# A change to a kernel

A Trainium2 kernel in raw Bass. Each change is traced through the code before it is run; then its result is given, and at the end why.

## The inputs

From the reference program:

~~~python
kernel_name = 'mk_gnn_preln_d4_gnn_r8_5c631a'
~~~

The reference program's inputs, by name, type and shape:

~~~text
x: float32 [12500, 64]
src: int32 [200000]
dst: int32 [200000]
edge_attr_64: float32 [200000, 64]
edge_weight: float32 [200000]
edge_weight_n2: float32 [200000]
L0_gnn_msg_W1: float32 [192, 64]
L0_gnn_msg_b1: float32 [64]
L0_gnn_msg_W2: float32 [64, 64]
L0_gnn_msg_b2: float32 [64]
L0_gnn_upd_W1: float32 [128, 64]
L0_gnn_upd_b1: float32 [64]
L0_gnn_upd_W2: float32 [64, 64]
L0_gnn_upd_b2: float32 [64]
L1_gnn_W: float32 [64, 64]
L1_gnn_b: float32 [64]
L1_gnn_deg_coeff: float32 [2]
L1_gnn_coeff_param: float32 [3]
L1_gnn_scale_param: float32 [1]
L2_gnn_W1_l: float32 [64, 64]
L2_gnn_b1_l: float32 [64]
L2_gnn_W1_r: float32 [64, 64]
L2_gnn_W2_l: float32 [64, 64]
L2_gnn_b2_l: float32 [64]
L2_gnn_W2_r: float32 [64, 64]
L3_gnn_attn_w: float32 [128, 1]
L3_gnn_lin_w: float32 [64, 128]
L3_gnn_lin_b: float32 [64]
~~~

## The kernel

This version passes the check below. Parts that the changes do not touch are left out, as marked.

~~~python
from contextlib import ExitStack
import concourse.bass as bass
from concourse import mybir
P = 128
D = 64
TPC = 8
CE = P * TPC
U = 8
LEAD = 4
HOTS = 4
KEPT = 2
KRING = 6
PE_TURNS = 4
EARLY = (2, 3)
GT = 10
# ... lines 16 to 20 left out
TG = 30
GE = P * TG
KF = 5
# ... lines 24 to 29 stand in the diff
BF16 = mybir.dt.bfloat16
ALU = mybir.AluOpType
ACT = mybir.ActivationFunctionType
AX = mybir.AxisListType.X
class Step:
    def __init__(self, sem):
        self.sem, self.before = sem, 0
    def at(self, g):
        return self.before + g + 1
def gnn_kernel(nc, a, out):
    N, E = a["x"].shape[0], a["src"].shape[0]
    def loop(eng, start, end):
        return nc.Fori(start, end, engines=bass.OrderedEngineSet([eng.engine]), hint_back_edge=True)
    C = -(-E // CE)
    NG = -(-(N + P) // (2 * P * GT)) * 2
    NT = NG * GT
    NPAD = NT * P
# ... lines 47 to 51 left out
    NGR = -(-E // GE)
# ... lines 53 to 55 left out
    with ExitStack() as ctx:
        def sb(name, shape, dt=F32):
            return ctx.enter_context(nc.sbuf_tensor(name, shape, dt))
        def sem(name):
            return ctx.enter_context(nc.semaphore(name))
# ... lines 61 to 64 left out
        att = dram("att", (NPAD, 3 * (D + 1)), BF16)
# ... lines 66 to 77 left out
        soft = dram("soft", (NPAD, D + 2))
        QUADS = C * KEPT // TPC
        kept_rows = dram("kept_rows", (C, P, KEPT * D))
        soft_dst = dram("soft_dst", (NPAD, 1))
        X = sb("X", [P, NT, D])
        acc = sb("acc", [P, NPAD])
# ... lines 84 to 89 left out
        ident = sb("ident", [P, P])
# ... lines 91 to 105 left out
        before_j = sb("before_j", [TG, TG], BF16)
        ones30 = sb("ones30", [TG, P], BF16)
        ident_b = sb("ident_b", [P, P], BF16)
# ... lines 109 to 128 stand in the diff
        ps = ctx.enter_context(nc.psum_tensor("ps", [P, 8, 512], F32))
# ... lines 130 to 135 stand in the diff
        def bc(v, shape):
            return v.broadcast_to(shape)
        ld = sem("loads")
        loads, index_loads = [], []
        ld_index, ld_weights, ld_groups, records_saved = sem("index_loads"), sem("weight_loads"), sem("group_loads"), sem("records_saved")
        def col(v):
            return v.rearrange("(a b) -> a b", b=1)
        def row(v):
            return v.rearrange("(a b) -> a b", a=1)
        def by_edge(v, lo, n):
            return v[lo:lo + n * CE].rearrange("(c p j) -> p c j", p=P, j=TPC)
        s_z = sem("zeroed")
        with nc.Block() as block:
            W1, U1 = a["L0_gnn_msg_W1"], a["L0_gnn_upd_W1"]
            loads += [
                (X[:, 0:FULL, :], a["x"][0:FULL * P].rearrange("(t p) d -> p t d", p=P)),
# ... lines 152 to 167 stand in the diff
            ]
            ints = acc[:, 0:2 * C * TPC].bitcast(I32).rearrange("p (k c j) -> p k c j", k=2, j=TPC)
            dsti = ints[:, 0]
            for t, v in ((srci, a["src"]), (dsti, a["dst"])):
                index_loads.append((t[:, 0:C - 1, :], by_edge(v, 0, C - 1)))
# ... lines 173 to 185 stand in the diff
                act.wait_ge(ld_weights, 16 * len(weight_loads))
            s_i = sem("iotas")
            @block.gpsimd
            def _(pool):
                pool.memset(ident[:], 0.0).then_inc(s_i, 1)
# ... lines 191 to 208 left out
                                   pattern=[[1, TG]], channel_multiplier=-1).then_inc(s_i, 1)
                pool.memset(select[:, TG - 1:TG], 1.0).then_inc(s_i, 1)
                pool.wait_ge(s_i, 15)
# ... lines 212 to 223 stand in the diff
                dve.memset(small[:, 1:2], 1.0).then_inc(s_z, 1)
                dve.memset(small[:, 8:9], -BIG).then_inc(s_z, 1)
                dve.memset(ones65[:], 1.0).then_inc(s_z, 1)
                dve.wait_ge(s_i, 6)
# ... lines 228 to 241 stand in the diff
            return ps[:, b, 0:n * SPAN].rearrange("p (t m) -> p t m", m=SPAN)[:, :, lo:hi]
        def each(v, n=GT):
            return v.rearrange("p (t o) -> p t o", o=1).broadcast_to([P, n, D])
        def one(v):
            return v.rearrange("p (t o) -> p t o", o=1)
        def node_rows(table, g):
# ... lines 248 to 253 stand in the diff
                for t in range(n):
                    lo = (t0 + t) * P
                    ins = pe.matmul(ps[:, place + b, t * SPAN:t * SPAN + m], lhsT[0:k, lo:lo + P], w, start=True, stop=True)
            return ins
        def phase(name, take, plan, rows, early=None, counting=None):
            with ExitStack() as scratch:
# ... lines 260 to 274 stand in the diff
                    if step not in used:
                        used.append(step)
                    ins.then_inc(steps[step].sem, 1)
                def after(eng, step, g, back=0):
                    if step not in steps:
                        steps[step] = Step(sem("node_" + step))
                    if not (isinstance(g, int) and g < back):
                        eng.wait_ge(steps[step].sem, steps[step].at(g - back))
                def rows_left(eng, k, s, turn):
                    if not (isinstance(turn, int) and turn < 2):
                        eng.wait_ge(out_sem[k][s], outs[k] + (turn - 1) * 16)
                def store(k):
                    table, buf, cols, step, _ = rows[k]
                    def f(sp, g, s, turn):
                        after(sp, step, g)
                        hold(sp)
                        with nc.allow_non_contiguous_dma("a column of scores"):
                            sp.dma_start(node_rows(table, g), group_of(T, g)[:, :, 0:cols] if buf == "T" else src_of[buf][s][:, :, 0:cols]).then_inc(out_sem[k][s], 16)
# ... lines 293 to 324 left out
                def v_soft(dve, g, s, turn):
# ... lines 326 to 338 left out
                    done(dve.scalar_tensor_tensor(group_of(X, g), tN[s][:], 0.0, group_of(X, g), ALU.max, ALU.add), "x")
                def v_xc(dve, g, s, turn):
                    if take not in (None, "prop"):
                        after(dve, "x", g)
                        hold(dve)
                    done(dve.tensor_reduce(st[s][:, 0, :], group_of(X, g), AX, ALU.add), "sum")
                    after(dve, "sum", g)
# ... lines 346 to 351 stand in the diff
                def v_h(dve, g, s, turn):
                    after(dve, "std", g)
                    done(dve.reciprocal(st[s][:, 4, :], st[s][:, 3, :]), "rstd")
                    after(dve, "rstd", g)
                    done(dve.scalar_tensor_tensor(hN[s][:, :, 0:D], xc[s][:], 0.0, each(st[s][:, 4, :]), ALU.max, ALU.mult), "h")
                def piece(g, k):
                    w = D + 1 if take == "msg" else D
# ... lines 359 to 368 left out
                    done(dve.tensor_tensor(piece(g, 2), rest[s][:], piece(g, 1), ALU.subtract), "pieces")
                def v_own(dve, g, s, turn):
# ... lines 371 to 391 stand in the diff
                def v_norm2(dve, g, s, turn):
                    after(dve, "wh_square", g)
                    done(dve.tensor_reduce(st[s][:, 5, :], xc[s][:], AX, ALU.add), "norm2")
                def v_scores(dve, g, s, turn):
                    v_own(dve, g, s, turn)
                    rows_left(dve, 1, s, turn)
                    hold(dve)
                    for b, t0, n in parts:
                        dve.tensor_copy(hN[s][:, t0:t0 + n, D + 1:D + 2], tiles_of(SECOND + b, n, D, D + 1))
                        dve.tensor_copy(tS[s][:, t0:t0 + n, :], tiles_of(SECOND + b, n, D + 1, D + 2))
                    done(dve.memset(hN[s][:, :, D:D + 1], 1.0), "row")
# ... lines 403 to 408 stand in the diff
                    if any(r[1] == "hN" for r in rows):
                        rows_left(act, 0, s, turn)
                    after(act, "turned", g, 2)
                    if take == "prop":
                        after(act, "rest", g, 2)
                    done(act.activation(hN[s][:, :, 0:D], xc[s][:], ACT.Square), "square")
# ... lines 415 to 418 left out
                def a_mid(act, g, s, turn):
                    after(act, "rest", g)
                    done(act.activation(piece(g, 1), rest[s][:], ACT.Copy), "mid")
                def a_std(act, g, s, turn):
                    after(act, "var", g)
                    done(act.activation(st[s][:, 3, :], st[s][:, 2, :], ACT.Sqrt, bias=small[:, 0:1], scale=1.0 / D), "std")
# ... lines 425 to 435 stand in the diff
                    for b, t0, n in parts:
                        ins = act.activation(rowsrc[s][:, t0:t0 + n, :], tiles_of(FIRST + b, n, 0, D), ACT.Copy)
# ... lines 438 to 442 left out
                def a_norm(act, g, s, turn):
                    after(act, "norm2", g)
                    done(act.activation(rN[s][:, :, D:D + 1], one(st[s][:, 5, :]), ACT.Sqrt), "row")
                def p_mean(pe, g, s, turn):
                    after(pe, "sums", g)
                    if take == "msg":
# ... lines 449 to 467 stand in the diff
                        after(pe, "zT", g)
# ... lines 469 to 493 stand in the diff
                def groups(eng, plan):
                    def iteration(i, k, hi):
# ... lines 496 to 509 left out
                def _(sp):
# ... lines 511 to 513 left out
                        groups(sp, sync_plan)
                    for k in range(len(rows)):
                        for s in range(2):
# ... lines 517 to 535 stand in the diff
                    def _(pool):
                        counting(pool)
                if take in ("prop", "sage1", "sage2"):
                    @block.gpsimd
                    def _(pool):
                        for g in range(NG):
                            nodes = slice(g * (GT * P), (g + 1) * (GT * P))
                            if take != "prop":
                                after(pool, "sums", g)
                            done(pool.memset(acc[0:TOP, nodes], 0.0), "zeroed")
                            if take == "sage2":
                                done(pool.memset(acc[TOP:TOP + 1, nodes], NEG), "no_max")
            for k in range(len(rows)):
# ... lines 549 to 555 stand in the diff
        s_const, n_const = sem("constant_columns"), [0]
        s_next = sem("next_bases")
        n_next = [0]
        def zero_records():
            half = REC0 + 3300
            with nc.Block() as block:
                @block.vector
                def _(dve):
                    dve.memset(acc[:, REC0:half], 0.0).then_inc(s_acc0, 1)
                @block.gpsimd
                def _(pool):
                    pool.memset(acc[:, half:REC1], 0.0).then_inc(s_acc0, 1)
                    pool.memset(acc[:, DST0:DST1], 0.0).then_inc(s_acc0, 1)
# ... lines 569 to 577 left out
        def edge_pass(name, stages, src_table, cols, bufs, programs, rows_user, oh_user="sums", win_user="pre",
                      last_stage="acc", win_table=None, wcols=0, wroom=0, edges=False, by_row=None, pe_turns=U, oht=F32, kept=0, paces=()):
            with ExitStack() as scope:
                S = {n: scope.enter_context(nc.semaphore(f"{name}_{n}")) for n in stages.split()}
                loaded = [scope.enter_context(nc.semaphore(f"{name}_loaded{k}")) for k in range(2)]
                row_in = [scope.enter_context(nc.semaphore(f"{name}_row{k}")) for k in range(2 if by_row is not None else 0)]
                kept_in = [scope.enter_context(nc.semaphore(f"{name}_kept{h}")) for h in range(U if kept else 0)]
                FETCHED = TPC - kept
                def buf(n, shape, dt=F32, k=2):
                    return [scope.enter_context(nc.sbuf_tensor(f"{name}_{n}{i}", shape, dt)) for i in range(k)]
# ... lines 588 to 608 left out
                with nc.Fori(0, rounds) as r:
# ... lines 610 to 650 left out
                    with nc.Block() as block:
                        if load_inc:
                            @block.sync
                            def _(sp):
                                def body(c, h, turn, last):
# ... lines 656 to 662 left out
                                    if edges:
                                        sp.wait_ge(S["edge_turned"], at(c, 2))
                                        hold(sp)
                                        lo = E - CE if last else c * CE
                                        rows = a["edge_attr_64"][bass.ds(lo, CE), :].rearrange("(p j) d -> p j d", j=TPC)
                                        sp.dma_start(B["edge"][b][:], rows).then_inc(loaded[b], 16)
                                def load_row(c, h, turn, last):
# ... lines 670 to 672 left out
                                    with nc.allow_non_contiguous_dma("a row for every partition"):
                                        sp.dma_start(B["row"][b][:], dst_rows[bass.ds(c, 1), :].broadcast_to([P, CE])).then_inc(row_in[b], 16)
# ... lines 675 to 718 left out
        def copy_indices(K, act, c, h, turn):
# ... lines 720 to 722 left out
            act.activation(B["idx"][h][:], cols_of(srci, c), ACT.Copy).then_inc(S["idx"], 1)
        def row_one_hot(K, dve, c, h, turn, user):
# ... lines 725 to 727 left out
            dve.tensor_scalar(B["OHT"][b][:].rearrange("p j n -> p (j n)"), B["row"][b][:], node_of[:, bass.ds(c, 1)], None, ALU.is_equal).then_inc(S["oht"], 1)
        def sum_by_node(K, pe, rows, m, c, h):
            S, B, at = K["S"], K["B"], K["at"]
            pe.wait_ge(S["acc"], at(c, 2))
            for j in range(TPC):
                ins = pe.matmul(ps[0:m, 6 + h % 2, 0:P], rows(j), B["OH"][h % HOTS][:, j, :], start=(j == 0), stop=(j == TPC - 1))
            ins.then_inc(S["sums"], 1)
        def add_sums(K, dve, m, c, h):
            S, at = K["S"], K["at"]
            first = dve.value_load(base_i[0:1, bass.ds(c, 1)], min_val=0, max_val=N)
            dve.wait_ge(S["sums"], at(c))
            dve.wait_ge(S["acc"], at(c, 1))
            w = acc[0:m, bass.ds(first, P)]
            dve.tensor_tensor(w, w, ps[0:m, 6 + h % 2, 0:P], ALU.add).then_inc(S["acc"], 1)
        def msg_dve_split(K, dve, c, h, turn):
            S, B, at, b = K["S"], K["B"], K["at"], h % 2
            hi, mid, lo = (B["winp"][b][:, k * D:(k + 1) * D] for k in range(3))
# ... lines 745 to 752 left out
            dve.tensor_tensor(lo, B["wrest"][b][:], mid, ALU.subtract).then_inc(S["wp_lo"], 1)
        def msg_dve(K, dve, c, h, turn):
            S, B, at, b = K["S"], K["B"], K["at"], h % 2
            dve.wait_ge(S["pre"], at(c))
            dve.wait_ge(S["sums"], at(c, 2))
            K["wait_gather"](dve, h, turn)
            dve.tensor_tensor(B["msg"][b][:, :, 0:D], ps[:, 4 + b, :].rearrange("p (j d) -> p j d", d=D), B["G"][h][:], ALU.add).then_inc(S["summed"], 1)
        def msg_dve_add(K, dve, c, h, turn):
            add_sums(K, dve, D + 1, c, h)
        def msg_act_prep(K, act, c, h, turn):
# ... lines 763 to 765 left out
            act.activation(B["edgeT"][b][:], banks(2)[:, 0:TPC // 2, :], ACT.Copy).then_inc(S["edgeT"], 1)
        def msg_act(K, act, c, h, turn):
            S, B, at, b = K["S"], K["B"], K["at"], h % 2
            act.wait_ge(S["summed"], at(c))
            act.activation(B["msg"][b][:, :, 0:D], B["msg"][b][:, :, 0:D], ACT.Relu).then_inc(S["msg"], 1)
# ... lines 771 to 791 left out
        def msg_pe_sum(K, pe, c, h, turn):
            S, B, at, b = K["S"], K["B"], K["at"], h % 2
            pe.wait_ge(S["msg"], at(c))
# ... lines 795 to 800 left out
        def in_acc(lo, dt=F32):
# ... lines 802 to 820 left out
        def group_setup():
            with ExitStack() as scope:
                def buf(n, shape, dt=F32):
                    return scope.enter_context(nc.sbuf_tensor("g_" + n, shape, dt))
                src_i, dst_i, ew, ew2, dst = g_src_i, g_dst_i, g_ew, g_ew2, g_dst
                src, blk, part, soft_p = (buf(n, [P, NGR, TG]) for n in ("src", "blk", "part", "softplus"))
                lo_hi, ends, lim = buf("lo_hi", [P, 2, NGR]), buf("ends", [NGR, 2]), buf("lim", [P, NT // 2])
                hi = buf("hi", [P, NGR])
                made, cut, turned, plus, weighed = (scope.enter_context(nc.semaphore("g_" + n)) for n in ("made", "cut", "turned", "plus", "weighed"))
                with nc.Block() as block:
# ... lines 831 to 838 left out
                    def _(dve):
# ... lines 840 to 843 left out
                        dve.tensor_copy(src[:], src_i).then_inc(made, 1)
# ... lines 845 to 927 left out
        def build_slots(name, groups, depth, final):
            with ExitStack() as scope:
# ... lines 930 to 934 left out
                def buf(n, shape, dt=F32, k=depth):
                    return [scope.enter_context(nc.sbuf_tensor(f"{name}_{n}{i}", shape, dt)) for i in range(k)]
# ... lines 937 to 1186 left out
        QS = -(-NGR // PC)
# ... lines 1188 to 1190 left out
        def att_slots():
            with ExitStack() as scope:
# ... lines 1193 to 1201 left out
                def place(i, s):
                    return i * 2 + s // QS, s % QS, i * (2 * QS) + s, min(PC, NGR - PC * (s % QS))
                with nc.Fori(0, rounds) as r:
                    with ExitStack() as inner:
                        def buf(n, shape, dt=F32, k=2):
                            return [inner.enter_context(nc.sbuf_tensor(f"att_{n}{i}", shape, dt)) for i in range(k)]
# ... lines 1208 to 1217 left out
                        far, own = buf("far", [P, 2, 3, W65], BF16), buf("own", [P, 2, NGR])
# ... lines 1219 to 1247 left out
                        def turned(k, m):
# ... lines 1249 to 1280 left out
                            dve.tensor_tensor(Vp[s % 4][:, 0:m, 2 * D:3 * D], V[s % 4][:, 0:m, :], Vp[s % 4][:, 0:m, D:2 * D], ALU.subtract).then_inc(S["lo"], 1)
# ... lines 1282 to 1331 left out
                        def pe_gather(pe, i, s):
# ... lines 1333 to 1340 left out
                            for c in range(m):
                                for f, bank in ((0, 0), (1, 2)):
                                    for half in range(2):
                                        rows_of = far[s // QS] if f == 0 else near[:, q * PC + c]
# ... lines 1345 to 1400 left out
        def slot_sums(name):
            with ExitStack() as scope:
# ... lines 1403 to 1410 left out
                def place(i, s):
# ... lines 1412 to 1417 left out
                with nc.Fori(0, rounds) as r:
                    with ExitStack() as inner:
                        def buf(n, shape, dt=F32, k=2):
                            return [inner.enter_context(nc.sbuf_tensor(f"{name}_{n}{i}", shape, dt)) for i in range(k)]
# ... lines 1422 to 1513 left out
                        def act_take(act, i, s):
# ... lines 1515 to 1517 left out
                            act.activation(G[s % RING][:, 0:m, :], ps[:, s % RING, 0:m * 3 * D].rearrange("p (c n) -> p c n", c=m), ACT.Copy).then_inc(S["taken"], 1)
# ... lines 1519 to 1541 left out
                        def pe_turn(pe, i, s):
# ... lines 1543 to 1551 left out
                            ins.then_inc(S["turned"], 1)
# ... lines 1553 to 1583 left out
        def soft_act_prep(K, act, c, h, turn):
# ... lines 1585 to 1587 left out
            act.activation(B["pen"][b][:], B["OHT"][b][:], ACT.Identity, bias=small[:, 8:9], scale=BIG).then_inc(S["pen"], 1)
# ... lines 1589 to 1599 left out
        def soft_pe_spread(K, pe, c, h, turn):
            S, B, at, b = K["S"], K["B"], K["at"], h % 2
            pe.wait_ge(S["lo"], at(c))
# ... lines 1603 to 1607 left out
        def soft_pe_peaks(K, pe, c, h, turn):
# ... lines 1609 to 1611 left out
            pe.matmul(ps[0:TOP + 1, 5, b * P:(b + 1) * P], B["win"][b][:, 1:2].broadcast_to([P, TOP + 1]), ident[:], start=True, stop=True).then_inc(S["peaks"], 1)
# ... lines 1613 to 1621 left out
        def soft_pe_ratio(K, pe, c, h, turn):
            S, B, at, b = K["S"], K["B"], K["at"], h % 2
            pe.wait_ge(S["ratio"], at(c))
            pe.wait_ge(S["acc"], at(c, 2))
            pe.matmul(ratios(b), ones65[:], B["ab"][b][:], start=True, stop=True).then_inc(S["rows"], 1)
        def soft_pe_sum(K, pe, c, h, turn):
            pe.wait_ge(K["S"]["msg"], K["at"](c))
            sum_by_node(K, pe, lambda j: K["B"]["msg"][h % 2][:, j, :], D + 1, c, h)
        def soft_dve_top(K, dve, c, h, turn):
# ... lines 1631 to 1642 left out
            hi, mid, lo = (B["parts"][b][:, 2 * k:2 * k + 2] for k in range(3))
# ... lines 1644 to 1651 left out
            dve.tensor_tensor(lo, q[:, 2:4], mid, ALU.subtract).then_inc(S["lo"], 1)
# ... lines 1653 to 1680 left out
        def soft_dve_msg(K, dve, c, h, turn):
            S, B, at, b = K["S"], K["B"], K["at"], h % 2
            dve.wait_ge(S["ex"], at(c))
            dve.wait_ge(S["sums"], at(c, 2))
            dve.tensor_tensor(B["msg"][b][:], B["G"][h][:, :, 0:D + 1], wide(B["e"][b][:, 4], D + 1), ALU.mult).then_inc(S["msg"], 1)
        def soft_dve_add(K, dve, c, h, turn):
# ... lines 1687 to 1690 left out
            dve.wait_ge(S["sums"], at(c))
            dve.wait_ge(S["acc"], at(c, 1))
# ... lines 1693 to 1698 left out
            dve.tensor_tensor(w, w, B["part"][b][:], ALU.add).then_inc(S["acc"], 1)
        two_banks = lambda b: ps[:, b:b + 2, :].rearrange("p b q -> p (b q)")
        def load_indices(sp):
            for dst, src in index_loads:
                sp.dma_start(dst, src).then_inc(ld_index, 16)
# ... lines 1704 to 1706 left out
        s_counted = sem("counted")
# ... lines 1708 to 1718 left out
        s_row_turn, s_row_cast, s_rows = sem("dst_rows_turned"), sem("dst_rows_cast"), sem("dst_rows_stored")
# ... lines 1720 to 1722 left out
        s_kept = sem("dst_kept")
        c_v, c_a, c_p = sem("setup_dve"), sem("setup_act"), sem("setup_pe")
        with nc.Block() as block:
# ... lines 1726 to 1743 left out
            def _(dve):
# ... lines 1745 to 1763 left out
                dve.memset(dstf[0:DUP, C - 1, :], -4.0 * P).then_inc(c_v, 1)
                dve.wait_ge(c_p, 1)
                for k in range(4):
# ... lines 1767 to 1773 stand in the diff
                    dst = (base_bc[:], hi_bc)[k // 2]
                    dve.tensor_copy(dst[:, (k % 2) * HALF:(k % 2 + 1) * HALF], ps[:, k, 0:HALF]).then_inc(c_v, 1)
                dve.tensor_copy(w_fold[:, 0:D], ps[0:D + 1, 7, 0:D]).then_inc(c_v, 1)
# ... lines 1777 to 1791 left out
            def _(act):
# ... lines 1793 to 1796 left out
                act.activation(coef[:, 7:8], coef[:, 7:8], ACT.Ln, bias=small[:, 1:2]).then_inc(c_a, 1)
                for k in range(4):
                    n = min(4, DT - 4 * k)
                    act.wait_ge(s_row_turn, k + 1)
                    act.activation(rows_made[:, 4 * k:4 * k + n, :], ps[:, k, 0:n * P].rearrange("p (k n) -> p k n", n=P), ACT.Copy).then_inc(s_row_cast, 1)
            @block.tensor
            def _(pe):
# ... lines 1804 to 1808 left out
                pe.transpose(ps[0:D, 6, 0:D], w_lin[:, D:2 * D], ident[0:D, 0:D]).then_inc(c_p, 1)
# ... lines 1810 to 1813 left out
                pe.matmul(ps[0:D + 1, 7, 0:D], w_msg2T[:], w_upd1[:], start=True, stop=True).then_inc(c_p, 1)
# ... lines 1815 to 1847 left out
        s_chunks, s_masked = sem("chunk_columns"), sem("chunks_masked")
        with nc.Block() as block:
# ... lines 1850 to 1855 left out
            def _(dve):
                dve.tensor_copy(chunk_iota[:], iota_f[:].rearrange("p (o n t) -> p o n t", o=1, t=1).broadcast_to([P, TPC // 2, P, 2])).then_inc(s_masked, 1)
# ... lines 1858 to 1875 left out
        again = sem("edge_columns_again")
# ... lines 1877 to 1880 left out
                sp.dma_start(srci[:].rearrange("p c j -> p (c j)"), src_kept[:]).then_inc(again, 16)
                sp.wait_ge(again, 32)
        phase("after_sage2", "sage2", {"v": [(1, "mean"), (2, "xc"), (2, "var"), (3, "scores"), (2, "h")],
                                       "a": [(0, "sums"), (2, "square"), (2, "std"), (2, "hT")],
                                       "p": [(1, "mean"), (3, "own"), (2, "turned")]},
              [(soft, "hN", D + 2, "row", 3), (soft_dst, "tS", 1, "row", 3)])
        edge_pass("soft", "drel oh idx oht pen scores top u peak hi rest mid lo joined peaks apart top_row less ratio rows spread e1 e2 e3 e4 ex msg scaled by part sums acc",
                  soft, D + 2,
                  [("msg", [P, TPC, D + 1], F32, 2), ("q", [P, 4], F32, 2), ("parts", [P, 6], BF16, 2), ("spread", [P, 2, TPC], F32, 2), ("e", [P, 5, TPC], F32, 2), ("apart", [1, P], F32, 2),
                   ("ab", [1, 2 * P], F32, 2), ("part", [D + 1, P], F32, 2), ("pen", [P, TPC, P], F32, 2), ("junk", [P, CE], F32, 1)],
                  {"dve": [(LEAD, one_hot), (LEAD + 4, soft_dve_add), (LEAD + 2, soft_dve_score), (LEAD, soft_dve_turned), (LEAD + 1, soft_dve_top), (LEAD + 2, soft_dve_row), (LEAD + 2, soft_dve_msg)],
                   "act": [(0, copy_indices), (LEAD + 2, soft_act_ex), (LEAD, soft_act_prep), (LEAD + 2, soft_act_ratio)],
                   "pe": [(LEAD + 2, soft_pe_spread), (LEAD + 2, soft_pe_peaks), (LEAD + 1, soft_pe_scores), (LEAD + 3, soft_pe_ratio), (LEAD + 3, soft_pe_sum)]},
                  rows_user="msg", win_user="peaks", win_table=soft_dst, wcols=1, wroom=1, by_row=0, oht=BF16, paces=(None, ("spread", U - 2), ("scores", U - 3), ("sums", U - 1)))
        edge_cols.close()
        phase("leave", "soft", {"v": [(1, "soft")], "a": [(0, "sums")], "p": [(1, "mean")]}, [])
        s_out = sem("out")
        with nc.Block() as block:
            @block.sync
            def _(sp):
                sp.dma_start(out[0:FULL * P].rearrange("(t p) d -> p t d", p=P), X[:, 0:FULL, :]).then_inc(s_out, 16)
                sp.dma_start(out[FULL * P:N], X[0:TAIL, FULL, :]).then_inc(s_out, 16)
# ... lines 1903 to 1918 left out
~~~

## The check

Each version is built for the chip and then run in the instruction-level simulator with its race detector on. The run must end, and the outputs must be finite and agree with the reference within bounds. A version can fail by a data race, a semaphore race, a deadlock, NaN or inf, wrong values, a read of memory that it has not written, or a refusal by the build. The simulator fills memory that was never written with NaN and refuses most reads of bytes that still belong to an earlier tile.

## Change 1, to the kernel above

~~~diff
--- before.py
+++ after.py
@@ -24,6 +24,7 @@
 PC = 7
 JP = TG // 2
 ROUND = 12582912.0
+SPAN = 66
 F32 = mybir.dt.float32
 I32 = mybir.dt.int32
 I16 = mybir.dt.int16
@@ -109,20 +110,17 @@
         iota256 = sb("iota256", [P, SB], BF16)
         iota_p1 = sb("iota_p1", [P, 2])
         ones65 = sb("ones65", [1, D + 1])
-        w_in = sb("w_in", [D + 1, 3 * D])
-        w_edge = sb("w_edge", [2 * D, 2 * D])
-        w_upd1 = sb("w_upd1", [D, D])
-        w_msg2 = sb("w_msg2", [D + 1, D])
-        w_msg2T = sb("w_msg2T", [D, D + 1])
+        PAIRED = "src dst upd upd2 att r1 r2 l1 l2 own".split()
+        PASSING, PASSING_BIAS = ("src", "dst", "upd"), ("dst", "upd", "upd2")
+        two = {n: sb("two_" + n, [2 * D, 2 * SPAN]) for n in PAIRED if n not in PASSING}
+        bias = {n: sb("bias_" + n, [P, D]) for n in ("att", "r1", "r2", "lin")}
+        for k, n in enumerate(PASSING):
+            two[n] = acc[:, NPAD - 2 * D - (k + 1) * 2 * SPAN:NPAD - 2 * D - k * 2 * SPAN]
+        for k, n in enumerate(PASSING_BIAS):
+            lo = NPAD - 2 * D - len(PASSING) * 2 * SPAN - (k + 1) * D
+            bias[n] = acc[:, lo:lo + D]
+        w_lin = acc[0:D, NPAD - 2 * D:NPAD]
         w_fold = sb("w_fold", [D + 1, D + 1])
-        w_upd2 = sb("w_upd2", [D + 1, D])
-        w_att = sb("w_att", [D + 1, D])
-        w_r1 = sb("w_r1", [D + 1, D])
-        w_l1 = sb("w_l1", [D, D])
-        w_r2 = sb("w_r2", [D + 1, D])
-        w_l2 = sb("w_l2", [D, D])
-        w_lin = sb("w_lin", [D, 2 * D])
-        w_own = sb("w_own", [D + 1, D + 2])
         w_hm = sb("w_hm", [D + 1, D + 1])
         coef = sb("coef", [P, 16])
         rdeg = sb("rdeg", [P, NT])
@@ -130,6 +128,10 @@
         edge_cols = ExitStack()
         dstf = edge_cols.enter_context(nc.sbuf_tensor("dstf", [P, C, TPC], F32))
         srci = edge_cols.enter_context(nc.sbuf_tensor("srci", [P, C, TPC], I32))
+        w_edge = edge_cols.enter_context(nc.sbuf_tensor("w_edge", [2 * D, 2 * D], F32))
+        w_upd1 = edge_cols.enter_context(nc.sbuf_tensor("w_upd1", [D, D], F32))
+        w_msg2 = edge_cols.enter_context(nc.sbuf_tensor("w_msg2", [D + 1, D], F32))
+        w_msg2T = edge_cols.enter_context(nc.sbuf_tensor("w_msg2T", [D, D + 1], F32))
         s_held = sem("held")
         def hold(eng):
             eng.sem_inc(s_held, 1)
@@ -152,16 +154,16 @@
                 (X[0:TAIL, FULL, :], a["x"][FULL * P:N]),
             ]
             weight_loads = [
-                (w_in[0:D, 0:D], W1[0:D]), (w_in[0:D, D:2 * D], W1[D:2 * D]), (w_edge[0:D, 0:D], W1[2 * D:3 * D]), (w_edge[D:2 * D, D:2 * D], W1[2 * D:3 * D]),
-                (w_in[0:D, 2 * D:3 * D], U1[D:2 * D]), (w_upd1[:], U1[0:D]),
-                (w_in[D:D + 1, D:2 * D], row(a["L0_gnn_msg_b1"])), (w_in[D:D + 1, 2 * D:3 * D], row(a["L0_gnn_upd_b1"])),
+                *[(two[n][h * D:(h + 1) * D, h * SPAN:h * SPAN + D], w) for h in range(2)
+                  for n, w in (("src", W1[0:D]), ("dst", W1[D:2 * D]), ("upd", U1[D:2 * D]))],
+                *[(bias[n][:], bc(row(a[b]), [P, D])) for n, b in (("dst", "L0_gnn_msg_b1"), ("upd", "L0_gnn_upd_b1"), ("upd2", "L0_gnn_upd_b2"))],
+                (w_edge[0:D, 0:D], W1[2 * D:3 * D]), (w_edge[D:2 * D, D:2 * D], W1[2 * D:3 * D]), (w_upd1[:], U1[0:D]),
                 (w_msg2[0:D], a["L0_gnn_msg_W2"]), (w_msg2[D:D + 1], row(a["L0_gnn_msg_b2"])),
-                (w_upd2[0:D], a["L0_gnn_upd_W2"]), (w_upd2[D:D + 1], row(a["L0_gnn_upd_b2"])),
-                (w_att[0:D], a["L1_gnn_W"]), (w_att[D:D + 1], row(a["L1_gnn_b"])),
-                (w_r1[0:D], a["L2_gnn_W1_r"]), (w_r1[D:D + 1], row(a["L2_gnn_b1_l"])), (w_l1[:], a["L2_gnn_W1_l"]),
-                (w_r2[0:D], a["L2_gnn_W2_r"]), (w_r2[D:D + 1], row(a["L2_gnn_b2_l"])), (w_l2[:], a["L2_gnn_W2_l"]),
-                (w_lin[:], a["L3_gnn_lin_w"]), (w_own[D:D + 1, 0:D], row(a["L3_gnn_lin_b"])),
-                (w_own[0:D, D:D + 1], a["L3_gnn_attn_w"][0:D]), (w_own[0:D, D + 1:D + 2], a["L3_gnn_attn_w"][D:2 * D]),
+                *[(two[n][h * D:(h + 1) * D, h * SPAN:h * SPAN + D], a[w]) for h in range(2)
+                  for n, w in (("upd2", "L0_gnn_upd_W2"), ("att", "L1_gnn_W"), ("r1", "L2_gnn_W1_r"), ("l1", "L2_gnn_W1_l"), ("r2", "L2_gnn_W2_r"), ("l2", "L2_gnn_W2_l"))],
+                *[(bias[n][:], bc(row(a[b]), [P, D])) for n, b in (("att", "L1_gnn_b"), ("r1", "L2_gnn_b1_l"), ("r2", "L2_gnn_b2_l"), ("lin", "L3_gnn_lin_b"))],
+                (w_lin[:], a["L3_gnn_lin_w"]),
+                *[(two["own"][h * D:(h + 1) * D, h * SPAN + D + k:h * SPAN + D + k + 1], a["L3_gnn_attn_w"][k * D:(k + 1) * D]) for h in range(2) for k in range(2)],
                 (coef[:, 0:2], bc(row(a["L1_gnn_deg_coeff"]), [P, 2])),
                 (coef[:, 2:5], bc(row(a["L1_gnn_coeff_param"]), [P, 3])),
                 (coef[:, 5:6], bc(row(a["L1_gnn_scale_param"]), [P, 1])),
@@ -173,13 +175,13 @@
                 index_loads.append((t[:, C - 1:C, :], by_edge(v, E - CE, 1)))
             @block.sync
             def _(sp):
-                sp.wait_ge(s_z, 4)
+                sp.wait_ge(s_z, 1)
                 for dst, src in loads:
                     sp.dma_start(dst, src).then_inc(ld, 16)
                 sp.wait_ge(ld, 16 * len(loads))
             @block.scalar
             def _(act):
-                act.wait_ge(s_z, 4)
+                act.wait_ge(s_z, len(PAIRED) + 2)
                 with nc.allow_non_contiguous_dma("columns of small weights"):
                     for dst, src in weight_loads:
                         act.dma_start(dst, src).then_inc(ld_weights, 16)
@@ -212,12 +214,12 @@
             @block.vector
             def _(dve):
                 dve.memset(X[:, FULL:NT, :], 0.0).then_inc(s_z, 1)
-                dve.memset(w_in[D:D + 1, 0:D], 0.0).then_inc(s_z, 1)
-                dve.memset(w_own[D:D + 1, D:D + 2], 0.0).then_inc(s_z, 1)
+                for n in PAIRED:
+                    dve.memset(two[n][:], 0.0).then_inc(s_z, 1)
                 dve.memset(w_edge[:], 0.0).then_inc(s_z, 1)
                 dve.memset(w_hm[:], 0.0).then_inc(s_z, 1)
                 dve.memset(w_fold[:, D:D + 1], 0.0).then_inc(s_z, 1)
-                dve.wait_ge(s_z, 6)
+                dve.wait_ge(s_z, len(PAIRED) + 4)
                 dve.memset(w_hm[D:D + 1, D:D + 1], 1.0).then_inc(s_z, 1)
                 dve.memset(w_fold[D:D + 1, D:D + 1], 1.0).then_inc(s_z, 1)
                 dve.memset(small[:, 0:1], 1.0e-5).then_inc(s_z, 1)
@@ -228,14 +230,13 @@
                 dve.tensor_copy(ident_b[:], ident[:]).then_inc(s_z, 1)
                 dve.memset(gstate[:], 0.0).then_inc(s_z, 1)
                 dve.memset(cmax[:], 0.0).then_inc(s_z, 1)
-                dve.wait_ge(s_z, 15)
+                dve.wait_ge(s_z, len(PAIRED) + 13)
         steps = {}
-        s_ones = sem("ones_row")
         out_sem = [[sem(f"rows_out{k}_{s}") for s in range(2)] for k in range(2)]
         outs = [0, 0]
         keepN = keep[:].rearrange("p (t d) -> p t d", d=D)
-        psT = ps[0:D, 0:3, :].rearrange("p b q -> p (b q)")
-        SPAN, PB = 66, 7
+        psT = ps[:, 0:2, :].rearrange("p b q -> p (b q)")
+        PB, GQ = 6, GT // 2
         parts = [(b, PB * b, min(PB, GT - PB * b)) for b in range(-(-GT // PB))]
         FIRST, SECOND = 3, 5
         def tiles_of(b, n, lo, hi):
@@ -248,6 +249,19 @@
             return table[bass.ds(g * (GT * P), GT * P), :].rearrange("(t p) d -> p t d", p=P)
         def group_of(t, g, t0=0, n=GT):
             return t[:, bass.ds(g * GT + t0, n), :]
+        def paired_products(pe, lhsT, n, m, place):
+            w = two[n][:].rearrange("k (h m) -> k h m", m=SPAN)[:, :, 0:m]
+            for q in range(GQ):
+                at = (2 * q % PB) * SPAN
+                to = ps[:, place + 2 * q // PB, at:at + 2 * SPAN].rearrange("p (h m) -> p h m", m=SPAN)[:, :, 0:m]
+                ins = pe.matmul(to, lhsT[:, q * P:(q + 1) * P], w, start=True, stop=True)
+            return ins
+        def turn_pairs(pe, rows_of):
+            for q in range(GQ):
+                ins = pe.transpose(psT[:, q * P:(q + 1) * P], rows_of(q), ident[:])
+            return ins
+        def wide_bias(n, tiles):
+            return bias[n][:].rearrange("p (o d) -> p o d", o=1).broadcast_to([P, tiles, D])
         def products(pe, lhsT, k, w, place):
             m = w.shape[1]
             for b, t0, n in parts:
@@ -260,15 +274,14 @@
                 used = []
                 def pair(n, shape):
                     return [scratch.enter_context(nc.sbuf_tensor(f"{name}_{n}{k}", shape, F32)) for k in range(2)]
-                xc, hN, hT = pair("xc", [P, GT, D]), pair("hN", [P, GT, D + 2]), pair("hT", [D + 1, GT * P])
+                xc, hN, hT = pair("xc", [P, GT, D]), pair("hN", [P, GT, D + 2 if take == "sage2" else D]), pair("hT", [2 * D, GQ * P])
                 st = pair("st", [P, 6, GT])
-                accS = pair("accS", [D + 1, GT * P]) if take not in (None, "prop") else None
-                zN, zT, rN = (pair("zN", [P, GT, D]), pair("zT", [D + 1, GT * P]), pair("rN", [P, GT, D + 1])) if take == "msg" else (None,) * 3
+                accS = pair("accS", [2 * D, GQ * P] if take in ("sage1", "sage2") else [D + 1, GT * P]) if take not in (None, "prop") else None
+                zN, zT, rN = (pair("zN", [P, GT, D]), pair("zT", [2 * D, GQ * P]), pair("rN", [P, GT, D + 1])) if take == "msg" else (None,) * 3
                 tN = pair("tN", [P, GT, D]) if take in (None, "sage1", "sage2", "soft") else None
                 tS = pair("tS", [P, GT, 1])
                 rest = rN if take == "msg" else xc
                 src_of = {"hN": hN, "tN": tN, "rN": rN, "tS": tS}
-                total_ones = [0]
                 def done(ins, step):
                     if step not in steps:
                         steps[step] = Step(sem("node_" + step))
@@ -346,6 +359,8 @@
                     done(dve.tensor_scalar(st[s][:, 1, :], st[s][:, 0, :], 1.0 / D, None, ALU.mult), "avg")
                     after(dve, "avg", g)
                     done(dve.tensor_tensor(xc[s][:], group_of(X, g), each(st[s][:, 1, :]), ALU.subtract), "xc")
+                    if take is None:
+                        dve.tensor_tensor(group_of(X, g), group_of(X, g), wide_bias("upd2", GT), ALU.add)
                 def v_var(dve, g, s, turn):
                     after(dve, "square", g)
                     done(dve.tensor_reduce(st[s][:, 2, :], hN[s][:, :, 0:D], AX, ALU.add), "var")
@@ -371,21 +386,21 @@
                     after(dve, "own", g)
                     hold(dve)
                     for b, t0, n in parts:
-                        ins = dve.tensor_copy(group_of(keepN, g, t0, n), tiles_of(SECOND + b, n, 0, D))
+                        ins = dve.tensor_tensor(group_of(keepN, g, t0, n), tiles_of(SECOND + b, n, 0, D), wide_bias({None: "upd", "prop": "r1", "sage1": "r2", "sage2": "lin"}[take], n), ALU.add)
                     done(ins, "kept")
                 def v_dst_row(dve, g, s, turn):
                     after(dve, "dst", g)
                     rows_left(dve, 1, s, turn)
                     hold(dve)
                     for b, t0, n in parts:
-                        ins = dve.tensor_copy(tN[s][:, t0:t0 + n, :], tiles_of(SECOND + b, n, 0, D))
+                        ins = dve.tensor_tensor(tN[s][:, t0:t0 + n, :], tiles_of(SECOND + b, n, 0, D), wide_bias("dst", n), ALU.add)
                     done(ins, "dst_row")
                 def v_wh(dve, g, s, turn):
                     after(dve, "own", g)
                     after(dve, "pieces", g, 2)
                     hold(dve)
                     for b, t0, n in parts:
-                        ins = dve.tensor_copy(rN[s][:, t0:t0 + n, 0:D], tiles_of(FIRST + b, n, 0, D))
+                        ins = dve.tensor_tensor(rN[s][:, t0:t0 + n, 0:D], tiles_of(FIRST + b, n, 0, D), wide_bias("att", n), ALU.add)
                     done(ins, "wh")
                     after(dve, "wh", g)
                     dve.scalar_tensor_tensor(group_of(X, g), rN[s][:, :, 0:D], coef[:, 12:13], group_of(X, g), ALU.mult, ALU.add)
@@ -403,6 +418,12 @@
                 def a_sums(act, g, s, turn):
                     after(act, "mean", g, 2)
                     hold(act)
+                    if take in ("sage1", "sage2"):
+                        both = acc[0:D, bass.ds(g * (GT * P), GT * P)].rearrange("p (q h n) -> p h q n", h=2, n=P)
+                        for h in range(2):
+                            ins = act.activation(accS[s][h * D:(h + 1) * D, :].rearrange("p (q n) -> p q n", n=P), both[:, h], ACT.Copy)
+                        done(ins, "sums")
+                        return
                     done(act.activation(accS[s][:], acc[0:D + 1, bass.ds(g * (GT * P), GT * P)], ACT.Copy), "sums")
                 def a_square(act, g, s, turn):
                     after(act, "xc", g)
@@ -425,11 +446,11 @@
                 def a_zT(act, g, s, turn):
                     after(act, "z_turned", g)
                     after(act, "upd", g, 2)
-                    done(act.activation(zT[s][0:D, :], psT[:, 0:GT * P], ACT.Copy), "zT")
+                    done(act.activation(zT[s][:], psT[:, 0:GQ * P], ACT.Copy), "zT")
                 def a_hT(act, g, s, turn):
                     after(act, "turned", g)
                     after(act, "dst" if take is None else "own", g, 2)
-                    done(act.activation(hT[s][0:D, :], psT[:, 0:GT * P], ACT.Copy), "hT")
+                    done(act.activation(hT[s][:], psT[:, 0:GQ * P], ACT.Copy), "hT")
                 def a_src_row(act, g, s, turn):
                     after(act, "src", g)
                     rows_left(act, 0, s, turn)
@@ -449,19 +470,20 @@
                         after(pe, "wh", g, 3)
                     else:
                         after(pe, "scaled", g, 1)
-                    w = {"msg": w_fold, "sage1": w_l1, "sage2": w_l2, "soft": w_hm}[take]
+                    if take in ("sage1", "sage2"):
+                        done(paired_products(pe, accS[s], {"sage1": "l1", "sage2": "l2"}[take], D, FIRST), "mean")
+                        return
+                    w = {"msg": w_fold, "soft": w_hm}[take]
                     done(products(pe, accS[s], w.shape[0], w[:], FIRST), "mean")
                 def p_z_turned(pe, g, s, turn):
                     after(pe, "z", g)
                     after(pe, "hT", g, 1)
                     hold(pe)
-                    for t in range(GT):
-                        ins = pe.transpose(psT[:, t * P:(t + 1) * P], zN[s][:, t, :], ident[:])
-                    done(ins, "z_turned")
+                    done(turn_pairs(pe, lambda q: zN[s][:, 2 * q:2 * q + 2, :].rearrange("p h d -> p (h d)")), "z_turned")
                 def p_upd(pe, g, s, turn):
                     after(pe, "zT", g)
                     after(pe, "x", g, 1)
-                    done(products(pe, zT[s], D + 1, w_upd2[:], SECOND), "upd")
+                    done(paired_products(pe, zT[s], "upd2", D, SECOND), "upd")
                 def p_turned(pe, g, s, turn):
                     after(pe, "h", g)
                     if take == "msg":
@@ -469,25 +491,23 @@
                     else:
                         after(pe, "hT", g, 1)
                     hold(pe)
-                    for t in range(GT):
-                        ins = pe.transpose(psT[:, t * P:(t + 1) * P], hN[s][:, t, 0:D], ident[:])
-                    done(ins, "turned")
+                    done(turn_pairs(pe, lambda q: hN[s][:, 2 * q:2 * q + 2, 0:D]), "turned")
                 def p_own(pe, g, s, turn):
                     after(pe, "hT", g)
                     if take == "msg":
                         after(pe, "pre", g, -2 if not isinstance(g, int) or g + 2 < NG else -(NG - 1 - g))
                         after(pe, "wh", g, 1)
-                        done(products(pe, hT[s], D + 1, w_att[:], FIRST), "own")
+                        done(paired_products(pe, hT[s], "att", D, FIRST), "own")
                         return
                     after(pe, {None: "dst_row", "sage2": "row"}.get(take, "kept"), g, 1)
-                    w = {None: w_in[:, 2 * D:3 * D], "prop": w_r1[:], "sage1": w_r2[:], "sage2": w_own[:]}[take]
-                    done(products(pe, hT[s], D + 1, w, SECOND), "own")
+                    n, m = {None: ("upd", D), "prop": ("r1", D), "sage1": ("r2", D), "sage2": ("own", SPAN)}[take]
+                    done(paired_products(pe, hT[s], n, m, SECOND), "own")
                 def p_src(pe, g, s, turn):
                     after(pe, "src_row", g, 1)
-                    done(products(pe, hT[s], D + 1, w_in[:, 0:D], FIRST), "src")
+                    done(paired_products(pe, hT[s], "src", D, FIRST), "src")
                 def p_dst(pe, g, s, turn):
                     after(pe, "kept", g)
-                    done(products(pe, hT[s], D + 1, w_in[:, D:2 * D], SECOND), "dst")
+                    done(paired_products(pe, hT[s], "dst", D, SECOND), "dst")
                 rowsrc = pair("rowsrc", [P, GT, D]) if take is None else None
                 src_of["rowsrc"] = rowsrc
                 made = locals()
@@ -517,19 +537,13 @@
                             sp.wait_ge(out_sem[k][s], outs[k] + 16 * (NG // 2))
                 @block.vector
                 def _(dve):
-                    for t in (hT if take != "soft" else []) + (zT or []):
-                        dve.memset(t[D:D + 1, :], 1.0).then_inc(s_ones, 1)
-                        total_ones[0] += 1
                     groups(dve, [(lag, made["v_" + f]) for lag, f in plan["v"]])
-                ones[0] += total_ones[0]
                 @block.scalar
                 def _(act):
                     if plan["a"]:
                         groups(act, [(lag, made["a_" + f]) for lag, f in plan["a"]])
                 @block.tensor
                 def _(pe):
-                    if ones[0]:
-                        pe.wait_ge(s_ones, ones[0])
                     groups(pe, [(lag, made["p_" + f]) for lag, f in plan["p"]])
                 if counting:
                     @block.gpsimd
@@ -549,7 +563,6 @@
                 outs[k] += 16 * (NG // 2)
             for n in used:
                 steps[n].before += NG
-        ones = [0]
         s_acc0 = sem("acc_zeroed")
         gathered = [sem(f"gathered{k}") for k in range(U)]
         stored = [sem(f"kept_stored{k}") for k in range(KRING)]
@@ -1767,7 +1780,8 @@
                     dve.tensor_reduce(small[0:HALF, 2 + k:3 + k], ps[0:HALF, k, 0:P], AX,
                                       (ALU.min, ALU.max)[k // 2]).then_inc(c_v, 1)
                 dve.tensor_copy(w_msg2T[:], ps[0:D, 4, 0:D + 1]).then_inc(c_v, 1)
-                dve.tensor_copy(w_own[0:D, 0:D], ps[0:D, 5, 0:D]).then_inc(c_v, 1)
+                dve.tensor_copy(two["own"][0:D, 0:D], ps[0:D, 5, 0:D])
+                dve.tensor_copy(two["own"][D:2 * D, SPAN:SPAN + D], ps[0:D, 5, 0:D]).then_inc(c_v, 1)
                 dve.tensor_copy(w_hm[0:D, 0:D], ps[0:D, 6, 0:D]).then_inc(c_v, 1)
                 dve.wait_ge(c_p, 2)
                 for k in range(4):
~~~

### Trace

1. The hunks in order.
 - `SPAN = 66` becomes global.
 - Most weight tensors are replaced by block-diagonal `two[n]` of [128, 132] and by `bias[n]` of [128, 64]. `src`, `dst`, `upd`, three biases and `w_lin` become slices of the tail of `acc`.
 - Four edge weights move to `edge_cols`.
 - `weight_loads` is rewritten, and the `s_z` waits and memsets are recounted.
 - `s_ones` goes, `psT` takes banks 0-1 on 128 partitions, and `PB` goes from 7 to 6.
 - New helpers are `paired_products`, `turn_pairs` and `wide_bias`.
 - `hN`, `hT`, `accS` and `zT` are reshaped.
 - `v_xc` adds a bias to `X`, and the evacuations add biases.
 - `a_sums` copies two halves, the PE steps use pairs, and the ones rows are removed.
 - The setup writes `two["own"]` twice.

2. Semaphore `s_z`. DVE increments it once for `X`, ten times for `PAIRED`, and once each for `w_edge`, `w_hm` and `w_fold`: 14 in all.
 - `dve.wait_ge(s_z, len(PAIRED) + 4)` is 14. The old value 6 covered the same list with two entries in place of ten.
 - The ACT wait, `len(PAIRED) + 2` = 12, covers `X`, the ten and `w_edge`; the ten and `w_edge` are the zeroed destinations of its DMAs.
 - SP waits for 1, the `X` memset, and its printed loads write `X`.
 - The final wait goes from 15 to 23, since two memsets became ten. All counts agree.

3. Weight layout. For h=1 the destination is rows 64:128, columns 66:130, and for h=0 it is rows 0:64, columns 0:64. The blocks are disjoint and the rest is zero.
 - The attention columns of `own` are 64, 65 for h=0 and 130, 131 for h=1. They stay inside 132 and meet no `w_lin` block.
 - ACT waits `16 * len(weight_loads)`, computed from the new list, so all loads land.

4. Do the pairs land where `tiles_of` reads?
 - q=0,1,2 give `at` 0, 132, 264 in bank place+0. q=3,4 give 2q%6 = 0, 2, hence 0 and 132 in place+1.
 - `parts` is (0,0,6), (1,6,4), so tile 6 is first in the second bank, as written.
 - The largest column is 264+132 = 396, below 512. FIRST uses banks 3-4 and SECOND uses 5-6, as before.
 - `products`, still used for `w_fold` and `w_hm`, walks the same `parts`, so its layout also agrees.

5. Transposes. q=0..3 fill columns 0:512 of bank 0, and q=4 fills 512:640, in bank 1. None crosses a bank.
 - The source is 128 nodes by (h,d), so output partition h*64+d holds tile 2q+h, matching the block rows of `two`.
 - ACT copies 640 columns into `hT` or `zT` of [128, 640]; every row is written.
 - For `hN` the operand keeps shape [128, 2, 64], with row step 66 in sage2. That is one partition dimension and two free steps, an encodable pattern. Whether the builder's shape check takes it without a rearrange is not printed.

6. Could the zero blocks carry a NaN across tiles? A product now contracts both tiles, so 0 times NaN would spread. Padding rows of `X` are memset to 0, and `std` has bias 1e-5, so `rstd` is finite. The sage sums take rows 0:D of `acc`, not the row holding NEG at `TOP` unless TOP were below D. The `no_max` write goes to a separate row after `acc[0:TOP]` is zeroed. Nothing printed brings in a non-finite value.

7. Every removed bias row needs a replacement.
 - msg_b1 is added in `v_dst_row`, upd_b1 in `v_own` under None, and att in `v_wh`.
 - r1 and r2 are added in `v_own` under prop and sage1, and lin under sage2. `src` had a zero row.
 - upd_b2 was in `w_upd2`. Now `v_xc` under `take is None` adds it to `X` once per group, after `xc` takes its reading, so the normalisation sees the old `X`.
 - The msg phase then adds the product without bias, and its own `xc` waits for `x`. The sum is the same if that unseen `x` step adds linearly, which the old bias row does not contradict.

8. The in-place `X` add carries no increment. Does anything read it too early?
 - Output and input have identical patterns, so the in-place add itself is harmless.
 - Readers of `X` come in the next phase. Later DVE steps of the group (`var`, `h`) wait on ACT and increment semaphores. The next block follows the end of this one.
 - No printed ACT or PE step of phase None reads `X`. This likely closes.

9. Evacuation operands. `tensor_tensor` takes one PSUM tensor and one SBUF broadcast. The Trainium skill's PSUM page allows one PSUM tensor input for VectorE, so it is legal. All start at partition 0, and the output is fp32 in SBUF.

10. `a_sums` in sage. `both[:, h]` is [64, 5, 128], and the target is `accS` rows 0:64, then 64:128.
 - ACT queues are strict FIFO, and only the second copy increments `sums`. The loop for `mean` waits on that. The pool memset of `acc` also waits for `sums`, after both reads.
 - Reuse is held by `after(act, "mean", g, 2)`. The second copy shifts 64 lanes from start partition 0 to 64, both quadrant starts.
 - `paired_products` then reads all 128 rows, all written. The increment count stays one per group.

11. Setup. The first `two["own"]` copy has lost its increment and the second carries it. Total `c_v` is unchanged, and both run on DVE in order, before the next blocks use them. Both read bank 5 under the wait that served the single copy.

12. Removed ones rows. The PE wait on `s_ones` disappears with all of its increments and the `ones` counter. `accS` under msg and soft still copies D+1 rows of `acc`. No stale waiter remains in the printed text.

13. `acc` aliases. The tail takes 128 + 3*132 + 3*64 = 716 columns. `w_lin` is read in setup; `src`, `dst`, `upd` and their biases, with upd2, are read only when `take is None`.
 - `dsti` starts at column 0. The record zeroing uses REC0..REC1 and DST0..DST1, whose values and place in the program are left out, as is what `counting` touches.
 - The printed pool zeroing of node columns is limited to prop, sage1 and sage2, all after phase None. No printed line overwrites the tail while it is needed, but the initial zeroing is unseen.

14. Lifetime and space. `w_edge` is needed by the message edge pass, and `w_upd1`, `w_msg2`, `w_msg2T` in setup. Their stack also holds `dstf` and `srci`, which that pass needs, so it should be open.
 - Resident weights go from 4364 to 4720 bytes plus 1284 in `edge_cols`: 1640 more at the peak. `hT` alone gives back 5120 bytes in phases.
 - The edge pass total cannot be formed. `hN` narrows to D except under sage2, the only printed user of D+1 and D+2.

15. Weighing. Counts, banks, block placement, biases and ordering all close. The riskiest new access is the phase-None read of weights kept in `acc`. The printed line that supports it is `if take in ("prop", "sage1", "sage2")`, which keeps that pool zeroing out of the phase. The remaining doubt is the unseen first zeroing, the edge pass space, and the 3-D transpose operand. The forecast is a pass.

Verdict before the run: it passes the check (chance of passing: 77 in 100).

### Result

The version was refused by the build.

~~~text
AssertionError: matmul: the stationary operand (lhsT) lowers to [[660, 128], [66, 2], [1, 64]], which must be a [K, M] pattern with exactly one free dimension (got 3 dims including the partition dim); slice or rearrange lhsT so its free dims merge (the compiler back end: "RHS AP can only have one free dimension")
  line 521, in groups: iteration(k // 2, k % 2, 2)
  line 519, in iteration: f(eng, i * 2 + s, s % 2, i + (s // 2 + 1))
  line 494, in p_turned: done(turn_pairs(pe, lambda q: hN[s][:, 2 * q:2 * q + 2, 0:D]), "turned")
  line 261, in turn_pairs: ins = pe.transpose(psT[:, q * P:(q + 1) * P], rows_of(q), ident[:])
~~~

## Trying a fix

Step 5 met this operand but left the builder's check open. In `[[660, 128], [66, 2], [1, 64]]`, 660 is GT * 66, and 66 against 64 keeps the free dims apart in `p_turned` under sage2. The transpose needs gap-free rows, while `soft` keeps D + 2 columns, hence a second tile.

~~~diff
--- before.py
+++ after.py
@@ -276,4 +276,5 @@
                     return [scratch.enter_context(nc.sbuf_tensor(f"{name}_{n}{k}", shape, F32)) for k in range(2)]
                 xc, hN, hT = pair("xc", [P, GT, D]), pair("hN", [P, GT, D + 2 if take == "sage2" else D]), pair("hT", [2 * D, GQ * P])
+                hP = pair("hP", [P, GT, D]) if take == "sage2" else hN
                 st = pair("st", [P, 6, GT])
                 accS = pair("accS", [2 * D, GQ * P] if take in ("sage1", "sage2") else [D + 1, GT * P]) if take not in (None, "prop") else None
@@ -369,5 +370,7 @@
                     done(dve.reciprocal(st[s][:, 4, :], st[s][:, 3, :]), "rstd")
                     after(dve, "rstd", g)
-                    done(dve.scalar_tensor_tensor(hN[s][:, :, 0:D], xc[s][:], 0.0, each(st[s][:, 4, :]), ALU.max, ALU.mult), "h")
+                    if take == "sage2":
+                        dve.scalar_tensor_tensor(hN[s][:, :, 0:D], xc[s][:], 0.0, each(st[s][:, 4, :]), ALU.max, ALU.mult)
+                    done(dve.scalar_tensor_tensor(hP[s][:], xc[s][:], 0.0, each(st[s][:, 4, :]), ALU.max, ALU.mult), "h")
                 def piece(g, k):
                     w = D + 1 if take == "msg" else D
@@ -492,5 +495,5 @@
                         after(pe, "hT", g, 1)
                     hold(pe)
-                    done(turn_pairs(pe, lambda q: hN[s][:, 2 * q:2 * q + 2, 0:D]), "turned")
+                    done(turn_pairs(pe, lambda q: hP[s][:, 2 * q:2 * q + 2, :].rearrange("p h d -> p (h d)")), "turned")
                 def p_own(pe, g, s, turn):
                     after(pe, "hT", g)
~~~

Rows of 64 merge into one free dim of 128. The new pair takes 5120 bytes, which the halved `hT` alone returns, and `accS` returns 5120 more. `v_h` of g + 2 rewrites `hP` after `v_scores` of g has waited for `own`, which follows `turned`. The `h` and `row` counts stay. What weighs against a pass is a fault hidden by the build stop, such as an overwrite of the weights in `acc` or the space of the edge pass. Chance of passing: 77 in 100.

The patched version passed the check.

The run confirms that `hP` with the flattening passes the check; the patched version was not run on a chip, and none of the three hunks was tried alone. The order of `v_scores` and `v_h` that the try gives follows from the printed lags and plan order only if `groups` walks the plan in that order; most of its loop is left out. The patch cures the fault for the check: the transposed rows now have no gap. It keeps the pairing and the wide `soft` row, and gives up 5120 bytes per partition in sage2 and a second DVE computation of the same values. It adds no wait.

## Why change 1 failed

The compiler back end allows a stationary operand one free dimension, a rule that comes from the message; two free dimensions merge into one when the outer step equals the inner count times the inner step. The phases other than sage2 meet that with `hN` at width `D`. Before the change `hN[s][:, t, 0:D]` took one tile at a time, so no tile step entered the operand, even at the wider row.

On a chip. The build refuses this version, so no program exists and nothing reaches a chip.

The trace in hindsight. Step 5 went wrong. It called the operand "one partition dimension and two free steps, an encodable pattern" and left the builder's check as unprinted, so encodability stood in for the narrower rule on the stationary operand. The printed diff gave a hint: `p_z_turned` flattens its pair with `.rearrange("p h d -> p (h d)")`, while `p_turned` omits it, where sage2's rows cannot be flattened. Step 15 then ranked the operand as a leftover doubt and forecast a pass.

The byte counts of step 14 hold. The old weights come to 4364 bytes per partition: 768 for `w_in`, 512 each for `w_edge` and `w_lin`, eight of 256, 260 for `w_msg2T` and 264 for `w_own`. The new resident ones are seven `two` of 528 and four `bias` of 256, 4720 bytes; `edge_cols` adds 512 + 256 + 256 + 260 = 1284. The total is 6004, which is 1640 more, with `w_fold` and `w_hm` left out on both sides as unchanged.

To carry over. When a change feeds several tiles at once to a transpose or matmul as the stationary operand, compute the free-dimension steps in every phase, and require that they merge into one: a slice of several adjacent columns that is narrower than its buffer's row does not merge across tiles.
